# A change to a kernel

A Trainium2 kernel in raw Bass. Each change is traced through the code before it is run; then its result is given, and at the end why.

## The inputs

The reference program's inputs, by name, type and shape:

~~~text
L0_attn_x: float32 [16, 512, 128]
L0_attn_M_init: float32 [128, 128]
L0_attn_eta_w: float32 [128]
L0_attn_eta_b: float32 [1]
L0_attn_alpha_w: float32 [128]
L0_attn_alpha_b: float32 [1]
L0_attn_gate_w: float32 [128]
L0_attn_gate_b: float32 [1]
L0_attn_vg_w1: float32 [128, 128]
L0_attn_vg_w2: float32 [128, 128]
L0_ffn_Wq: float32 [128, 128]
L0_ffn_bq: float32 [128]
L0_ffn_Wk: float32 [128, 128]
L0_ffn_bk: float32 [128]
L0_ffn_Wv: float32 [128, 128]
L0_ffn_bv: float32 [128]
L0_ffn_Wo: float32 [128, 128]
L0_ffn_bo: float32 [128]
L0_ffn_router_w: float32 [128, 1]
L0_ffn_router_b: float32 [1]
L0_ffn_W1: float32 [4, 128, 512]
L0_ffn_b1: float32 [4, 512]
L0_ffn_W2: float32 [4, 512, 128]
L0_ffn_b2: float32 [4, 128]
L0_ffn_ln1_g: float32 [128]
L0_ffn_ln1_b: float32 [128]
L0_ffn_ln2_g: float32 [128]
L0_ffn_ln2_b: float32 [128]
~~~

## The kernel

This version passes the check below. Parts that the changes do not touch are left out, as marked.

~~~python
from collections import namedtuple
from contextlib import ExitStack
import concourse.bass as bass
from concourse import mybir
F32 = mybir.dt.float32
BF16 = mybir.dt.bfloat16
I32 = mybir.dt.int32
ACT = mybir.ActivationFunctionType
ALU = mybir.AluOpType
# ... lines 10 to 15 stand in the diff
Inputs = namedtuple("Inputs", _ATTN + _FFN)
def column(ap):
# ... lines 18 to 24 stand in the diff
    NCH = S // CH
    HALVES = P // CH
    TPB = S // P
    CW = CH + 1
    G = 2
    GB = B // G
    QUARTERS = 4
    STRIP = 32
    STRIPS = P // STRIP
    TQ = TILES // QUARTERS
    with ExitStack() as ctx:
        def sb(name, shape, dt=F32):
            return ctx.enter_context(nc.sbuf_tensor(name, shape, dt))
        def sem(name):
            return ctx.enter_context(nc.semaphore(name))
# ... lines 40 to 42 left out
        coef_keep = sb("coef_keep", [P, NCH, B])
        coef_err = sb("coef_err", [P, NCH, B])
        w1t = sb("w1t", [P, D])
        w2t = sb("w2t", [P, D])
        minit_t = sb("minit_t", [P, D])
        with ExitStack() as c2:
            def sb2(name, shape, dt=F32):
# ... lines 50 to 56 stand in the diff
            rstd = sb2("rstd", [P, TILES])
            neghalf = sb2("neghalf", [P, TILES])
            sumsq = sb2("sumsq", [P, 3, TILES])
            kinv = sb2("kinv", [P, TILES])
            halfmask = sb2("halfmask", [P, HALVES])
            key_w = sb2("key_w", [P, TILES, 2, HALVES])
            vecs = sb2("vecs", [P, 3])
            gate_rep = sb2("gate_rep", [P, P])
            token_rep = sb2("token_rep", [P, 2, STRIP])
            strips = sb2("strips", [P, STRIPS])
            select = sb2("select", [P, STRIPS, P])
            strip_bias = sb2("strip_bias", [P, 1])
            sig_sum = sb2("sig_sum", [P, B // 2, NCH])
            biases = sb2("biases", [P, 3])
            raw_w = sb2("raw_w", [P, 3, D])
            sig = sb2("sig", [P, B // 2, S])
            gate = sb2("gate", [P, B, NCH])
            alpha = sb2("alpha", [P, B, NCH])
            eta = sb2("eta", [P, B, NCH])
            ps_t = c2.enter_context(nc.psum_tensor("ps_t", [P, 2, S], F32))
            ps_g = c2.enter_context(nc.psum_tensor("ps_g", [P, 2, S], F32))
            ps_k = c2.enter_context(nc.psum_tensor("ps_k", [P, TILES, 2, HALVES], F32))
            ps_w = c2.enter_context(nc.psum_tensor("ps_w", [P, 4, P], F32))
            ps_b = c2.enter_context(nc.psum_tensor("ps_means", [P, STRIPS, B // 2, NCH], F32))
            x_in = [sem2(f"x_in{q}") for q in range(QUARTERS)]
            w_in = sem2("w_in")
            consts = sem2("consts")
# ... lines 84 to 106 left out
            block = c2.enter_context(nc.Block())
            x_rows = io.x.rearrange("b s d -> (b s) d").rearrange("(i p) d -> p i d", p=P)
# ... lines 109 to 112 left out
            def _(sp):
                for q in range(QUARTERS):
                    sp.dma_start(x_tok[:, quarter(q), :], x_rows[:, quarter(q), :]).then_inc(x_in[q], 16)
                later_loads(sp)
            @block.scalar
            def _(act):
                for n, w in enumerate((io.M_init, io.vg_w1, io.vg_w2)):
                    act.dma_start(raw_w[:, n, :], w).then_inc(w_in, 16)
                for n, (w, b) in enumerate(((io.eta_w, io.eta_b), (io.alpha_w, io.alpha_b), (io.gate_w, io.gate_b))):
                    act.dma_start(vecs[:, n:n + 1], column(w)).then_inc(w_in, 16)
                    act.dma_start(biases[:, n:n + 1], on_all(b, 1)).then_inc(w_in, 16)
                act.wait_ge(w_in, 16 * 9)
                for k in range(STRIPS):
                    strip = slice(k * STRIP, (k + 1) * STRIP)
                    act.activation(strip_bias[strip, :], biases[strip, k % 2:k % 2 + 1], ACT.Copy).then_inc(bias_done, 1)
                def spread(b, r):
                    act.wait_ge(t_done, b + 1)
                    at = slice(b, b + 1) if b.__class__ is int else bass.ds(b, 1)
                    act.activation(xhat[:, at, :, 0:CH], ps_t[:, r, :].rearrange("p (a c t) -> p a c t", a=1, t=CH),
                                   ACT.Copy).then_inc(xhat_done, 1)
# ... lines 133 to 151 left out
            def _(pool):
                pool.memset(ident[:], 0.0).then_inc(consts, 1)
                pool.memset(ones[:], 1.0).then_inc(consts, 1)
# ... lines 155 to 158 left out
                pool.affine_select(out=ident[:], in_=ident[:], compare_op=ALU.not_equal, fill=1.0, base=0,
# ... lines 160 to 169 left out
                for q in range(QUARTERS):
# ... lines 171 to 178 left out
                    pool.tensor_scalar(sumsq[:, 2, at], sumsq[:, 1, at], float(D), 1e-10, ALU.mult, ALU.max)\
                        .then_inc(sumsq_step, 1)
                    pool.wait_ge(sumsq_step, 3 * q + 3)
                    pool.tensor_tensor(kinv[:, at], sumsq[:, 2, at], neghalf[:, at], ALU.pow).then_inc(kinv_done, 1)
                    halves = halfmask[:].rearrange("p (a h) -> p a h", a=1).broadcast_to([P, TQ, HALVES])
                    pool.wait_ge(kinv_done, q + 1)
                    pool.tensor_tensor(key_w[:, at, 0, :], kinv[:, at].rearrange("p (i a) -> p i a", a=1)
# ... lines 186 to 191 stand in the diff
                    pe.wait_ge(key_w_done, 2 * (b * TPB // TQ) + 2)
                    for i in range(b * TPB, (b + 1) * TPB):
                        mm = pe.matmul(ps_k[:, i].rearrange("p k h -> p (k h)"), xn[:, i, :],
                                       key_w[:, i].rearrange("p k h -> p (k h)"), start=True, stop=True)
                    if b == B - 1:
                        mm.then_inc(key_mm, 1)
# ... lines 198 to 208 left out
                for b in range(B):
# ... lines 210 to 212 left out
                    for j in range(TPB):
                        mm = pe.transpose(ps_t[:, b % 2, j * P:(j + 1) * P], xn[:, b * TPB + j, :], ident[:])
                    mm.then_inc(t_done, 1)
                    if b == 0:
                        pe.wait_ge(w_in, 16 * 9)
                        for n in range(3):
                            mm = pe.transpose(ps_w[:, n, :], raw_w[:, n, :], ident[:])
# ... lines 220 to 235 left out
            def _(dve):
                def statistics(q):
                    dve.wait_ge(x_in[q], 16)
                    for i in range(q * TQ, (q + 1) * TQ):
                        dve.bn_stats(stats[:, i, :], x_tok[:, i, :]).then_inc(stat_done, 1)
# ... lines 241 to 246 left out
                def normalise(q):
                    dve.wait_ge(rstd_done, q + 1)
                    for i in range(q * TQ, (q + 1) * TQ):
                        ins = dve.tensor_scalar(xn[:, i, :], x_tok[:, i, :], meanvar[:, i, 0:1], rstd[:, i:i + 1],
# ... lines 251 to 254 left out
                for q in range(QUARTERS):
# ... lines 256 to 258 left out
                    if q == 0:
# ... lines 260 to 262 left out
                        dve.tensor_scalar(gate_rep[:], ones[:], vecs[:, 2:3], None, ALU.mult).then_inc(rep_done, 1)
                        for n in range(2):
                            dve.tensor_scalar(token_rep[:, n, :], ones[:, 0:STRIP], vecs[:, n:n + 1], None, ALU.mult)\
                               .then_inc(rep_done, 1)
                        for k in range(STRIPS):
                            dve.tensor_scalar(select[:, k, :], ones[:], strips[:, k:k + 1], None, ALU.mult)\
# ... lines 269 to 293 left out
        with ExitStack() as c3:
            def sb3(name, shape, dt=F32):
                return c3.enter_context(nc.sbuf_tensor(name, shape, dt))
            def sems(name):
                return [c3.enter_context(nc.semaphore(f"{name}{g}")) for g in range(G)]
            y = sb3("y", [P, G, GB, CH])
            hid = sb3("hid", [P, G, GB * CH])
            lead = sb3("lead", [P, G, GB])
            hsum = sb3("hsum", [P, G, GB])
            err = sb3("err", [P, G, GB])
            err_s = sb3("err_s", [P, G, GB])
            diag = sb3("diag", [P, G, GB, D])
            mta = sb3("mta", [P, B, D])
            sq = sb3("sq", [P, G, 2, D])
            ssq = sb3("ssq", [P, G, GB])
            norm2 = sb3("norm2", [P, G, GB])
            norm = sb3("norm", [P, G, GB])
            norm_inv = sb3("norm_inv", [P, G, GB])
            scale = sb3("scale", [P, G, GB])
            keep = sb3("keep", [P, G, GB])
            half = sb3("half", [P, GB])
            ps_y = [c3.enter_context(nc.psum_tensor(f"ps_y{g}", [P, 2, 512], F32)) for g in range(G)]
            ps_h = [c3.enter_context(nc.psum_tensor(f"ps_h{g}", [P, 512], F32)) for g in range(G)]
            ps_v = [c3.enter_context(nc.psum_tensor(f"ps_v{g}", [P, 512], F32)) for g in range(G)]
            start_done = c3.enter_context(nc.semaphore("start_done"))
# ... lines 319 to 323 left out
            norm_mm, norm_c, norm_done, ninv_a, ninv_b, scale_done = (
                sems(n) for n in ("norm_mm", "norm_c", "norm_done", "ninv_a", "ninv_b", "scale_done"))
            block = c3.enter_context(nc.Block())
# ... lines 327 to 334 left out
            def at(c):
                return slice(c, c + 1) if c.__class__ is int else bass.ds(c, 1)
            @block.tensor
            def _(pe):
# ... lines 339 to 342 left out
                def sums(g, c):
                    pe.wait_ge(hsum_done[g], c + 1)
                    pe.matmul(ps_h[g][:, 0:GB], w2t[:], hsum[:, g], start=True, stop=True).then_inc(hs_mm[g], 1)
                def body(c, first, last):
                    for g in range(G):
                        if not first:
                            pe.wait_ge(ssq_done[g], c * GB)
                            pe.matmul(ps_h[g][:, 0:GB], ones[:], ssq[:, g, :], start=True, stop=True).then_inc(norm_mm[g], 1)
                            if g == G - 1:
# ... lines 352 to 357 left out
                    for g in range(G):
                        pe.wait_ge(y_done[g], c + 1)
                        pe.matmul(ps_h[g][:], w1t[:], y[:, g].rearrange("p b t -> p (b t)"), start=True, stop=True)\
                          .then_inc(h_mm[g], 1)
                    if not last:
                        sums(0, c)
                    second(0, c + 1)
# ... lines 365 to 371 stand in the diff
                                mm = pe.matmul(ps_y[g][:, k, :], ones[:],
# ... lines 373 to 390 stand in the diff
                            act.wait_ge(v_mm[g], c)
                        act.activation(hid[:, g], ps_h[g][:], ACT.Silu).then_inc(h_done[g], 1)
                steps(nc.scalar, body)
            @block.gpsimd
            def _(pool):
                pool.memset(half[:], 0.5).then_inc(start_done, 1)
                def body(c, first, last):
                    if not first:
                        for g in range(G):
                            pool.wait_ge(norm_c[g], c)
                            pool.tensor_tensor(norm[:, g], norm2[:, g], half[:], ALU.pow).then_inc(norm_done[g], 1)
                    for g in range(G):
                        if last:
                            continue
                        if not first:
# ... lines 406 to 413 left out
                        pool.tensor_tensor(mta[:, g * GB:(g + 1) * GB, :], mt[:, g * GB:(g + 1) * GB, :],
                                           factor.rearrange("p (b a) -> p b a", a=1).broadcast_to([P, GB, D]),
# ... lines 416 to 419 left out
            def _(dve):
                dve.wait_ge(start_done, 1)
                dve.tensor_copy(mt[:], minit_t[:].rearrange("p (a d) -> p a d", a=1).broadcast_to([P, B, D]))\
                   .then_inc(start_done, 1)
                def outputs(g, c, done):
                    dve.wait_ge(v_mm[g], done)
                    dve.wait_ge(y_done[g], done)
                    dve.tensor_tensor(vg_t[:, g * GB:(g + 1) * GB, bass.ds(c * CH, CH)],
# ... lines 428 to 437 stand in the diff
                        if not first:
                            dve.wait_ge(norm_done[g], c)
                            dve.tensor_scalar(norm_inv[:, g], norm[:, g], 1e-6, None, ALU.add).then_inc(ninv_a[g], 1)
                            dve.wait_ge(ninv_a[g], c)
                            dve.reciprocal(norm_inv[:, g], norm_inv[:, g]).then_inc(ninv_b[g], 1)
                            dve.wait_ge(ninv_b[g], c)
# ... lines 444 to 448 left out
                        if first:
                            dve.tensor_copy(out_y, y_part(g, 0, CH)).then_inc(y_done[g], 1)
                            dve.tensor_copy(out_lead, y_part(g, CH, CW)).then_inc(lead_done[g], 1)
                        else:
                            if g == G - 1:
# ... lines 454 to 456 left out
                            dve.tensor_tensor(out_y, y_part(g, 0, CH), s.broadcast_to([P, 2, HB, CH]), ALU.mult)\
                               .then_inc(y_done[g], 1)
                            dve.tensor_tensor(out_lead, y_part(g, CH, CW), s, ALU.mult).then_inc(lead_done[g], 1)
                    def error(g):
                        dve.wait_ge(hs_mm[g], c + 1)
                        dve.wait_ge(lead_done[g], c + 1)
                        dve.scalar_tensor_tensor(out=err[:, g], in0=ps_h[g][:, 0:GB], scalar=1.0 / CH, in1=lead[:, g],
# ... lines 464 to 468 left out
                        dve.tensor_tensor(diag[:, g], ident[:].rearrange("p (a d) -> p a d", a=1).broadcast_to([P, GB, D]),
                                          err_s[:, g].rearrange("p (b a) -> p b a", a=1).broadcast_to([P, GB, D]),
                                          ALU.mult).then_inc(diag_done[g], 1)
                    def update(g):
                        dve.wait_ge(mta_done[g], c + 1)
                        if not first:
# ... lines 475 to 482 left out
                    if not last:
                        for g in range(G):
# ... lines 485 to 488 left out
                    outputs(0, c, c + 1)
                    if last:
                        outputs(1, c, c + 1)
                    else:
                        update(0)
                        update(1)
# ... lines 495 to 517 stand in the diff
            ("k", 15, 2), ("v", 17, 2), ("mx0", 19, 1), ("o0", 21, 0), ("o1", 23, 0), ("rk", 27, -1), ("o2", 29, 0))
    MIDDLE = 18
    LOOP_FROM, LOOP_TO = 2, 14
    FIRST, LAST = -2, B
    def valid(i, d):
        return 0 <= i + d < B
    def uses_before(i, name):
        order = [n for n, _, _ in MISC]
        if i.__class__ is int:
# ... lines 527 to 529 left out
    def used(i, name):
        if i.__class__ is int and not valid(i, [d for n, _, d in MISC if n == name][0]):
# ... lines 532 to 535 left out
    def wait(engine, semaphore, value):
        if value.__class__ is not int or value > 0:
            engine.wait_ge(semaphore, value)
# ... lines 539 to 546 left out
        for i in range(LOOP_TO, LAST + 1):
            body(i, i % 2)
    def on(i, d):
        return i.__class__ is not int or valid(i, d)
    sp_passed, pool_passed, _ = passed_by
    with ExitStack() as ctx:
        def sb(name, shape, dt=F32):
# ... lines 554 to 560 stand in the diff
        vareps = sb("vareps", [P, T])
        rstd = sb("rstd", [P, T])
        neghalf = sb("neghalf", [P, T])
        z = sb("z", [P, T, D])
        z_t = sb("z_t", [P, S])
# ... lines 566 to 578 stand in the diff
        attn = sb("attn", [P, T, H, HD])
        a_t = sb("a_t", [P, S])
        r_in = sb("r_in", [P, T, D])
        stats2 = sb("stats2", [P, T, 6])
        mv2 = sb("mv2", [P, T, 2])
        vareps2 = sb("vareps2", [P, T])
        rstd2 = sb("rstd2", [P, T])
# ... lines 586 to 592 left out
        lower = sb("lower", [P, P])
        place = sb("place", [P, T, E])
        pos_i = sb("pos_i", [P, T], I32)
        stacks = nc.dram_tensor("stacks", (2, 2, H, TERMS, HD, S), BF16, kind="Internal").ap()
        maxima = nc.dram_tensor("maxima", (2, 2, SHIFTS, PAIRS // 2 * T, P), BF16, kind="Internal").ap()
        ps_s = ctx.enter_context(nc.psum_tensor("ps_s", [P, 2, 2, S], F32))
        ps_x = ctx.enter_context(nc.psum_tensor("ps_x", [P, 2, S], F32))
# ... lines 600 to 606 stand in the diff
        stat_done = sem("stat_done")
        vareps_done = sem("vareps_done")
        mean_done = sem("mean_done")
        rstd_done = sem("rstd_done")
        z_done = sem("z_done")
        zb_done = sem("zb_done")
        split_step = sem("split_step")
# ... lines 614 to 637 left out
        kprod_done = sem("kprod_done")
        res_done = sem("res_done")
        keys_done = sem("keys_done")
        route_step = sem("route_step")
        hot_done = sem("hot_done")
        place_step = sem("place_step")
        pos_done = sem("pos_done")
# ... lines 645 to 651 stand in the diff
        def tokens(b):
            return slice(b * T, b * T + T) if b.__class__ is int else bass.ds(b * T, T)
        def tile_of(b, t):
            return slice(b * T + t, b * T + t + 1) if b.__class__ is int else bass.ds(b * T + t, 1)
        def seq(b):
            return slice(b, b + 1) if b.__class__ is int else bass.ds(b, 1)
        def by_tile(ap):
            return ap.rearrange("p (t d) -> p t d", d=D)
        def bcast_rows(ap):
# ... lines 661 to 673 stand in the diff
                        sp.dma_start(stacks[r, side, :, n, :, :], parts[:, order[n], side, :]).then_inc(spilled, 16)
            def stack(r, half, landed):
                pairs = slice(half * PAIRS // 2, (half + 1) * PAIRS // 2)
                rows = stacks.rearrange("r s (pr hh) n d t -> r s hh (n d) pr t", hh=2)
                both = stacks.rearrange("r s (pr hh) n d t -> r s (hh n d) pr t", hh=2)
                sp.dma_start(qs[r][0:PROWS, pairs, :], both[r, 0, :, pairs, :]).then_inc(landed, 16)
                for hh in range(2):
                    sp.dma_start(ks[r][:].rearrange("p (pr hh) t -> p pr hh t", hh=2)[HROWS * hh:HROWS * (hh + 1), pairs, hh, :],
                                 rows[r, 1, hh, :, pairs, :]).then_inc(landed, 16)
            def spill_maxima(half):
                own = PAIRS // 2 * T
                for hh in range(2):
                    sp.dma_start(maxima[half, hh].rearrange("n m t -> m n t"), mparts[own * hh:own * (hh + 1), half])\
                      .then_inc(mspilled[half], 16)
            def shift(b, r, half, landed):
                wait(sp, mspilled[half], 32 * (b + 1))
                sp.dma_start(qs[r][PROWS:KROWS, half * PAIRS // 2:(half + 1) * PAIRS // 2, :],
                             maxima[half].rearrange("hh n (pr q) t -> (hh n) pr (q t)", q=T)).then_inc(landed, 16)
# ... lines 692 to 708 left out
                if on(i, 2):
                    wait(sp, qk_mm, i * SLOTS + SLOTS // 2)
                    wait(sp, spilled, SPILLS * (i + 3))
                    stack(r, 0, st0_in)
            steps(nc.sync, body)
            sp.wait_ge(st0_in, STACKS * B)
# ... lines 715 to 720 stand in the diff
                wait(pe, misc_free, uses_before(i, name))
                tiles = [slice(t * P, (t + 1) * P) for t in range(T)]
                if name == "vg":
                    wait(pe, vg_copied, i + 3)
                    for t in tiles:
                        mm = pe.transpose(ps_m[:, t], vg_now[:, t], ident[:])
                elif name == "z":
                    wait(pe, z_done, T * (i + 3))
                    for n, t in enumerate(tiles):
                        mm = pe.transpose(ps_m[:, t], z[:, n, :], ident[:])
                elif name in "qkv":
                    if name == "v":
                        for t in tiles:
                            mm = pe.matmul(ps_m[:, t], z_t[:, t], wv[:], start=True, stop=True)
                    else:
                        mm = pe.matmul(ps_m[:], (wq if name == "q" else wk)[:], z_t[:], start=True, stop=True)
                elif name[:2] == "mx":
                    half = int(name[2])
                    wait(pe, max_done, UNITS * (i + 1) if half else UNITS * (i + 1) + UNITS // 2)
                    mm = pe.transpose(ps_m[0:H // 2 * T, 0:P], mx[:, half, :], ident[:])
                elif name[0] == "o":
                    g = int(name[1])
                    wait(pe, o_done, QUADS * (i - 1) + g + 1 if g == 3 else QUADS * i + g + 1)
                    for t in tiles:
                        mm = pe.transpose(ps_m[:, t], o_t[:, g % 2, t], ident[:])
                elif name == "at":
                    for n, t in enumerate(tiles):
                        mm = pe.transpose(ps_m[:, t], attn[:, n].rearrange("p h d -> p (h d)"), ident[:])
                elif name == "wo":
                    for t in tiles:
                        mm = pe.matmul(ps_m[:, t], a_t[:, t], wo[:], start=True, stop=True)
                elif name == "rk":
                    wait(pe, hot_done, i)
                    ahead = hot[:].rearrange("p t e -> p (t e)")
                    for k in range(T + 1):
                        mm = pe.matmul(ps_m[:, 0:(T + 1) * E], (ones if k else lower)[:],
                                       ahead[:, (T - k) * E:(2 * T + 1 - k) * E], start=(k == 0), stop=(k == T))
                mm.then_inc(misc_full, 1)
            def maxima_of(i, r, n):
                h, qt = n // T, n % T
                wait(pe, max_done, UNITS * (i + 1) + n - 1)
                pe.matmul(ps_x[:, n % 2, :], qs[1 - r][0:PROWS, h // 2, qt * P:(qt + 1) * P],
                          ks[1 - r][0:PROWS, h, :], start=True, stop=True).then_inc(mx_mm, 1)
            def values(b, r, v):
# ... lines 765 to 770 left out
                for j in range(4):
                    mm = pe.matmul(ps_o[32 * j:32 * j + VW, :], vaug[r][:, kt, 4 * g + j, :], prob[:, v % RING, j, :],
                                   start=(kt == 0), stop=(kt == T - 1))
                mm.then_inc(pv_mm, 1)
            def body(i, r):
                for s in range(SLOTS):
                    if on(i, 1):
                        if s == 0:
                            wait(pe, st0_in, STACKS * (i + 2))
                        if s == SLOTS // 2:
                            wait(pe, st1_in, STACKS * (i + 2))
                        maxima_of(i, r, 2 * s)
# ... lines 783 to 790 stand in the diff
                        wait(pe, exp_done, i * SLOTS + s - 1)
                        for hh in range(2):
                            mm = pe.matmul(ps_s[:, s % 2, hh, :], ks[r][0:KROWS, 2 * pair + hh, kt * P:(kt + 1) * P],
                                           qs[r][0:KROWS, pair, :], start=True, stop=True)
                        mm.then_inc(qk_mm, 1)
                    if on(i, 1):
# ... lines 797 to 807 left out
        def _(act):
            act.wait_ge(w_in, 16 * LOADS)
            def body(i, r):
                for s in range(SLOTS):
# ... lines 812 to 817 left out
                    if s == slot_of("z") and on(i, 2):
                        act.wait_ge(misc_full, used(i, "z"))
                        act.activation(z_t[:], ps_m[:], ACT.Copy).then_inc(misc_free, 1)
                    if s == slot_of("at") and on(i, -1):
                        act.wait_ge(misc_full, used(i, "at"))
                        act.activation(a_t[:], ps_m[:], ACT.Copy).then_inc(misc_free, 1)
                    for n, name in enumerate("qk"):
                        if s == slot_of(name) and on(i, 2):
# ... lines 826 to 828 left out
                            act.activation(qk[:, n, :], ps_m[:], ACT.Identity, bias=bqk[:, n:n + 1]).then_inc(qk_done, 1)
                            if n == 0:
                                wait(act, spilled, SPILLS * (i + 2))
                            act.activation(parts[:, 0, n, :], ps_m[:], ACT.Identity, bias=bqk[:, n:n + 1])\
# ... lines 833 to 836 left out
                    for g, at, d in ((3, 3, -1), (0, 11, 0), (1, 19, 0), (2, 27, 0)):
                        if s == at and on(i, d):
                            b = i + d
                            act.wait_ge(pv_mm, b * (SLOTS // 2) + 4 * g + 4)
                            wait(act, misc_full, (used(i - 1, "o2"), used(i, "o3"), used(i, "o0"), used(i - 1, "o1"))[g])
                            act.activation(o_t[:, g % 2, :], ps_o[:], ACT.Copy).then_inc(o_done, 1)
            steps(nc.scalar, body)
# ... lines 844 to 853 stand in the diff
                .then_inc(consts, 1)
            pool.iota(count[:], [[SEG, E]], base=0, channel_multiplier=0, allow_small_or_imprecise_dtypes=True)\
# ... lines 856 to 867 stand in the diff
            def body(i, r):
                if on(i, 2):
                    wait(pool, misc_full, used(i - 1, "vg"))
                    passed()
                    pool.tensor_copy(vg_now[:].rearrange("p (a s) -> p a s", a=1), vg_t[:, seq(i + 2), :]).then_inc(vg_copied, 1)
                if on(i, 1):
# ... lines 874 to 876 left out
                    pool.tensor_copy(vaug[1 - r][:, :, :, 0:HD],
                                     v_c[1 - r][:].rearrange("p t (h d) -> p t h d", d=HD)).then_inc(vaug_done, 1)
                if on(i, 2):
# ... lines 880 to 885 left out
                    pool.tensor_tensor(vg_t[:, seq(i + 2), :].rearrange("p a (t d) -> p (a t) d", d=D), z[:],
# ... lines 887 to 903 left out
                if on(i, -1):
                    wait(pool, scattered, 16 * T * (i - 1))
                    passed()
                    pool.tensor_copy(row[:, :, D:2 * D], x_tok[:, tokens(i - 1), :]).then_inc(res_done, 1)
# ... lines 908 to 919 left out
                    pool.tensor_scalar(number[:], number[:], float(S), 0.0, ALU.add, ALU.add).then_inc(x2_done, 1)
                if on(i, -1):
                    pool.wait_ge(pos_done, i)
                    pool.wait_ge(x2_done, i)
                    passed()
                    for t in range(T):
                        pool.indirect_dma_start(rows_dram, bass.IndirectOffsetOnAxis(ap=pos_i[:, t:t + 1], axis=0),
                                                row[:, t, :], None).then_inc(scattered, 16)
            steps(nc.gpsimd, body)
# ... lines 929 to 936 stand in the diff
                n = 2 * b + half
                rows = slice(0, H // 2 * T)
                dve.wait_ge(misc_full, use)
                wait(dve, (sh0_in, sh1_in)[half], SHIFTED * b)
                dve.tensor_copy(mparts[:, half, 0, :], ps_m[rows, 0:P]).then_inc(msplit_step, 1)
                dve.wait_ge(msplit_step, 3 * n + 1)
# ... lines 943 to 948 left out
            def normalise_quad(b, g, use):
                dve.wait_ge(misc_full, use)
                sums = ps_m[:].rearrange("p (t j c) -> p t j c", t=T, c=VW)
                dve.reciprocal(rden[:].rearrange("p t (j a) -> p t j a", a=1), sums[:, :, :, HD:HD + 1]).then_inc(rden_done, 1)
                dve.wait_ge(rden_done, QUADS * b + g + 1)
                dve.tensor_tensor(attn[:, :, 4 * g:4 * g + 4, :], sums[:, :, :, 0:HD],
                                  rden[:].rearrange("p t (j a) -> p t j a", a=1).broadcast_to([P, T, 4, HD]),
                                  ALU.mult).then_inc(misc_free, 1)
            def body(i, r):
                for s in range(SLOTS):
                    if s == 2 and on(i, 0):
                        split_maxima(i, 1, r, used(i, "mx1"))
                    if s == 4 and on(i, 2):
                        dve.wait_ge(misc_full, used(i, "vg"))
                        dve.tensor_tensor(x_tok[:, tokens(i + 2), :], x_tok[:, tokens(i + 2), :], by_tile(ps_m[:]), ALU.add)\
                           .then_inc(misc_free, 1)
                    if s == 5 and on(i, 2):
                        for t in range(T):
                            dve.bn_stats(stats[:, t, :], x_tok[:, tile_of(i + 2, t), :]).then_inc(stat_done, 1)
# ... lines 968 to 974 left out
                    if s in (8, 9) and on(i, 2):
# ... lines 976 to 979 left out
                        for t in range((s - 8) * T // 2, (s - 7) * T // 2):
                            dve.tensor_scalar(z[:, t:t + 1, :], x_tok[:, tile_of(i + 2, t), :], mv[:, t, 0:1], rstd[:, t:t + 1],
                                              ALU.subtract, ALU.mult).then_inc(z_done, 1)
                    if s == 12 and on(i, -1):
                        dve.wait_ge(misc_full, used(i, "wo"))
                        wait(dve, tnorm_done, T * (i - 1))
                        dve.tensor_tensor(r_in[:], vg_t[:, seq(i - 1), :].rearrange("p a (t d) -> p (a t) d", d=D),
                                          by_tile(ps_m[:]), ALU.add).then_inc(misc_free, 1)
                    if s == 13 and on(i, -1):
                        dve.wait_ge(misc_free, used(i, "wo"))
# ... lines 990 to 1014 left out
                    if s == 25 and on(i, -1):
# ... lines 1016 to 1019 left out
                        dve.tensor_scalar(route[:, 1, :], route[:, 0, :], router_b[:, 0:1], None, ALU.add)\
# ... lines 1021 to 1028 left out
                    if s == 26 and on(i, -1):
# ... lines 1030 to 1033 left out
                        dve.tensor_tensor(hot[:, T:2 * T, :], route_i[:, 2, :].rearrange("p (t a) -> p t a", a=1)
                                          .broadcast_to([P, T, E]), e_iota[:], ALU.is_equal).then_inc(hot_done, 1)
                    if s == 28 and on(i, -1):
# ... lines 1037 to 1039 left out
                        dve.tensor_tensor(place[:], ranks[:, 0:T, :], count[:].rearrange("p (a e) -> p a e", a=1)
                                          .broadcast_to([P, T, E]), ALU.add).then_inc(place_step, 1)
# ... lines 1042 to 1060 left out
                    if on(i, 1):
                        for n in (2 * s, 2 * s + 1):
                            h, qt = n // T, n % T
                            half = h // (H // 2)
                            col = (h % 2 * (PAIRS // 2) + h // 2 % (PAIRS // 2)) * T + qt
# ... lines 1066 to 1073 left out
def experts_program(nc, io, ident, rows_dram, seg, row_w, block_w, count, passed_by, out):
    B, S, D = io.x.shape
    E, _, F = io.W1.shape
    N = B * S
    NB = N // block_w + E - 1
    T = block_w // P
# ... lines 1080 to 1084 left out
    with ExitStack() as ctx:
        def sb(name, shape, dt=F32):
            return ctx.enter_context(nc.sbuf_tensor("e_" + name, shape, dt))
        def sem(name):
            return ctx.enter_context(nc.semaphore("e_" + name))
# ... lines 1090 to 1100 left out
        first = sb("first", [P, NB])
# ... lines 1102 to 1121 left out
        ps_a = ctx.enter_context(nc.psum_tensor("ps_a", [P, block_w], F32))
        ps_f = ctx.enter_context(nc.psum_tensor("ps_f", [P, FT, block_w], F32))
        ps_y = ctx.enter_context(nc.psum_tensor("ps_y", [P, block_w], F32))
        ps_b = ctx.enter_context(nc.psum_tensor("ps_b", [P, block_w], F32))
        consts = sem("consts")
        params_in = sem("params_in")
# ... lines 1128 to 1149 left out
        block = ctx.enter_context(nc.Block())
        def wait(engine, semaphore, value):
            if value.__class__ is not int or value > 0:
                engine.wait_ge(semaphore, value)
# ... lines 1154 to 1160 left out
        def bcast(ap):
            return ap.rearrange("p (a d) -> p a d", a=1).broadcast_to([P, T, D])
# ... lines 1163 to 1187 left out
        def _(sp):
            sp.dma_start(ln_gb[:, 0, :], on_all(io.ln2_g, D)).then_inc(params_in, 16)
            sp.dma_start(ln_gb[:, 1, :], on_all(io.ln2_b, D)).then_inc(params_in, 16)
            for e in range(E):
                sp.dma_start(biases_all[:, e, 0:FT], io.b1[e].rearrange("(f p) -> p f", p=P),
                             allow_slow_non_contiguous=True).then_inc(params_in, 16)
                sp.dma_start(biases_all[:, e, FT:FT + 1], column(io.b2[e])).then_inc(params_in, 16)
# ... lines 1195 to 1203 left out
            sp.wait_ge(params_in, 32 * (E + 1))
            sp.wait_ge(padded, 16 * (2 * E - 1))
            def body(j, r, before):
                at = slice(j, j + 1) if j.__class__ is int else bass.ds(j, 1)
# ... lines 1208 to 1216 left out
                sp.dma_start(w1[r][:], io.W1[one].rearrange("a p f -> p (a f)")).then_inc(weights_in[r], 16)
                sp.dma_start(w2[r][:], io.W2[one].rearrange("a (f p) d -> p (a f) d", p=P)).then_inc(weights_in[r], 16)
# ... lines 1219 to 1221 left out
        def _(pe):
            def turn(j, r, arrived):
                pe.wait_ge(rows_in[r], 16 * arrived)
                wait(pe, xt_done, j)
                for t in range(T):
                    mm = pe.transpose(ps_a[:, t * P:(t + 1) * P], rows[r][:, t, 0:D], ident[:])
# ... lines 1228 to 1234 left out
            def layer2(j, r, before):
                wait(pe, y_done, j)
                for f in range(FT):
                    if f == FT // 2 and (j.__class__ is not int or j < NB - 1):
# ... lines 1239 to 1242 left out
            def back(j, r):
                pe.wait_ge(y_done, j + 1)
                wait(pe, r_done, j)
                for t in range(T):
                    mm = pe.transpose(ps_b[:, t * P:(t + 1) * P], y_t[r][:, t * P:(t + 1) * P], ident[:])
                mm.then_inc(back_mm, 1)
            def body(j, r, before):
                layer1(j, r, before + 1)
                if j.__class__ is not int or j > 0:
# ... lines 1252 to 1257 left out
        def _(act):
            def inputs(j, r):
                act.wait_ge(xt_mm, j + 1)
                wait(act, hid_mm, (j - 1) * FT)
                act.activation(x_t[r][:], ps_a[:], ACT.Copy).then_inc(xt_done, 1)
# ... lines 1263 to 1272 left out
            def body(j, r, before):
                act.wait_ge(weights_in[r], 48 * (before + 1))
                middle(j, r)
                if j.__class__ is not int or j < NB - 1:
# ... lines 1277 to 1281 left out
        def _(dve):
# ... lines 1283 to 1296 left out
            chain(dve.tensor_tensor(passed_e[:], block_no[:].rearrange("p (n a) -> p n a", a=1).broadcast_to([P, NB, E]),
                                    ends[:].rearrange("p (a e) -> p a e", a=1).broadcast_to([P, NB, E]), ALU.is_ge))
            chain(dve.tensor_reduce(expert[:], passed_e[:], AX.X, ALU.add))
            chain(dve.tensor_tensor(passed_e[:], passed_e[:], n_blocks[:].rearrange("p (a e) -> p a e", a=1)
                                    .broadcast_to([P, NB, E]), ALU.mult))
            chain(dve.tensor_reduce(first[:], passed_e[:], AX.X, ALU.add))
            chain(dve.tensor_tensor(work[:, 0, :], block_no[:], first[:], ALU.subtract))
# ... lines 1304 to 1308 left out
            dve.wait_ge(params_in, 32 * (E + 1))
# ... lines 1310 to 1340 left out
def program(nc, io, out):
    B, S, D = io.x.shape
    E = io.W1.shape[0]
    TILES = B * S // P
    BLOCK_W = 512
    ROW_W = 2 * D + 4
    SEG = B * S + BLOCK_W
    with ExitStack() as ctx:
        ident = ctx.enter_context(nc.sbuf_tensor("ident", [P, P], F32))
        ones = ctx.enter_context(nc.sbuf_tensor("ones", [P, P], F32))
        count = ctx.enter_context(nc.sbuf_tensor("count", [P, E], F32))
        passed_by = [ctx.enter_context(nc.semaphore(f"{engine}_passed")) for engine in ("sp", "pool", "dve")]
        rows_dram = nc.dram_tensor("rows", (E * SEG + (E - 1) * BLOCK_W, ROW_W), F32, kind="Internal").ap()
        with ExitStack() as tokens:
            x_tok = tokens.enter_context(nc.sbuf_tensor("x_tok", [P, TILES, D], F32))
            vg_t = tokens.enter_context(nc.sbuf_tensor("vg_t", [P, B, S], F32))
            wq, wk, wv, wo = (tokens.enter_context(nc.sbuf_tensor(n, [P, D], F32)) for n in ("wq", "wk", "wv", "wo"))
# ... lines 1358 to 1363 stand in the diff
                sp.dma_start(bqk[:, 0:1], column(io.bq)).then_inc(params_in, 16)
                sp.dma_start(bqk[:, 1:2], column(io.bk)).then_inc(params_in, 16)
                for n, w in enumerate((io.bv, io.bo, io.ln1_g, io.ln1_b)):
# ... lines 1367 to 1375 stand in the diff
    import concourse.bacc as bacc
    from concourse.bass_utils import run_bass_kernel_spmd
    nc = bacc.Bacc("TRN2", target_bir_lowering=False, num_devices=1)
    arrays, aps = {}, []
    for name in ["L0_attn_" + n for n in _ATTN] + ["L0_ffn_" + n for n in _FFN]:
        a = np.ascontiguousarray(inputs[name])
# ... lines 1382 to 1386 left out
~~~

## The check

Each version is built for the chip and then run in the instruction-level simulator with its race detector on. The run must end, and the outputs must be finite and agree with the reference within bounds. A version can fail by a data race, a semaphore race, a deadlock, NaN or inf, wrong values, a read of memory that it has not written, or a refusal by the build. The simulator fills memory that was never written with NaN and refuses most reads of bytes that still belong to an earlier tile.

## Change 1, to the kernel above

~~~diff
--- before.py
+++ after.py
@@ -10,6 +10,10 @@
 AX = mybir.AxisListType
 P = 128
 EPS = 1e-5
+N_HEAD = 16
+SPLIT = 3
+PRODUCTS = 6
+VALUE_W = 32
 _ATTN = ("x", "M_init", "eta_w", "eta_b", "alpha_w", "alpha_b", "gate_w", "gate_b", "vg_w1", "vg_w2")
 _FFN = ("Wq", "bq", "Wk", "bk", "Wv", "bv", "Wo", "bo", "router_w", "router_b", "W1", "b1", "W2", "b2",
         "ln1_g", "ln1_b", "ln2_g", "ln2_b")
@@ -18,7 +22,7 @@
     return ap.rearrange("(p a) -> p a", a=1)
 def on_all(ap, n):
     return ap.rearrange("(a n) -> a n", a=1).broadcast_to([P, n])
-def memory_program(nc, io, x_tok, vg_t, ident, ones, later_loads):
+def memory_program(nc, io, x_tok, vg_t, ident, ones, later_loads, later_constants):
     B, S, D = io.x.shape
     TILES = B * S // P
     CH = 64
@@ -50,7 +54,7 @@
                 return c2.enter_context(nc.sbuf_tensor(name, shape, dt))
             def sem2(name):
                 return c2.enter_context(nc.semaphore(name))
-            xn = sb2("xn", [P, TILES, D])
+            xn = vg_t[:].rearrange("p b (j d) -> p (b j) d", d=D)
             stats = sb2("stats", [P, TILES, 6])
             meanvar = sb2("meanvar", [P, TILES, 2])
             vareps = sb2("vareps", [P, TILES])
@@ -186,6 +190,7 @@
                                        .broadcast_to([P, TQ, HALVES]), halves, ALU.mult).then_inc(key_w_done, 1)
                     pool.wait_ge(key_w_done, 2 * q + 1)
                     pool.tensor_tensor(key_w[:, at, 1, :], halves, key_w[:, at, 0, :], ALU.subtract).then_inc(key_w_done, 1)
+                later_constants(pool)
             @block.tensor
             def _(pe):
                 def mean_keys(b):
@@ -365,7 +370,6 @@
                     if last:
                         second(1, c + 1)
                     else:
-                        sums(1, c)
                         for g in range(G):
                             pe.wait_ge(diag_done[g], c + 1)
                             for k in range(2):
@@ -373,18 +377,26 @@
                                                diag[:, g, k * HB:(k + 1) * HB, :].rearrange("p b d -> p (b d)"),
                                                start=True, stop=True)
                                 mm.then_inc(spread_mm[g], 1)
+                                if g == 0 and k == 0:
+                                    sums(1, c)
                 steps(nc.tensor, body)
             @block.scalar
             def _(act):
+                def squared_norms(g, c):
+                    act.wait_ge(norm_mm[g], c)
+                    act.activation(norm2[:, g], ps_h[g][:, 0:GB], ACT.Copy).then_inc(norm_c[g], 1)
                 def body(c, first, last):
                     if not first:
                         for g in range(G):
                             for b in range(GB):
+                                if g == 1 and b == 3:
+                                    squared_norms(0, c)
                                 act.wait_ge(mt_done[g], c * GB + (b + 1 - GB))
                                 if b >= 2:
                                     act.wait_ge(ssq_done[g], c * GB + (b - 1 - GB))
                                 act.activation(sq[:, g, b % 2, :], mt[:, g * GB + b, :], ACT.Square,
                                                accum_out=ssq[:, g, b:b + 1]).then_inc(ssq_done[g], 1)
+                        squared_norms(1, c)
                     for g in range(G):
                         act.wait_ge(h_mm[g], c + 1)
                         if not first:
@@ -428,10 +440,6 @@
                                       ps_v[g][:].rearrange("p (b t) -> p b t", t=CH), y[:, g], ALU.add)\
                        .then_inc(v_done[g], 1)
                 def body(c, first, last):
-                    if not first:
-                        for g in range(G):
-                            dve.wait_ge(norm_mm[g], c)
-                            dve.tensor_copy(norm2[:, g], ps_h[g][:, 0:GB]).then_inc(norm_c[g], 1)
                     for g in range(G):
                         if not first and g == G - 1:
                             outputs(g, c - 1, c)
@@ -495,23 +503,23 @@
                 steps(nc.vector, body)
 def attention_program(nc, io, x_tok, vg_t, ident, ones, rows_dram, SEG, row_w, count, passed_by, loaded):
     B, S, D = io.x.shape
-    H = 16
+    H = N_HEAD
     HD = D // H
     SCALE = HD ** -0.5
     T = S // P
     PAIRS = H // 2
     LOADS = 12
     QUADS = H // 4
-    TERMS = 6
+    TERMS = PRODUCTS
     HROWS = TERMS * HD
     PROWS = 2 * HROWS
-    SHIFTS = 3
+    SHIFTS = SPLIT
     KROWS = PROWS + 2 * SHIFTS
     Q_PARTS = (0, 0, 1, 0, 1, 2)
     K_PARTS = (1, 0, 0, 2, 1, 0)
     SLOTS = 32
     UNITS = 64
-    VW = 32
+    VW = VALUE_W
     RING = 4
     E = io.W1.shape[0]
     MISC = (("mx1", 1, 0), ("vg", 3, 2), ("o3", 5, -1), ("at", 7, -1), ("z", 9, 2), ("wo", 11, -1), ("q", 13, 2),
@@ -554,7 +562,7 @@
             return ctx.enter_context(nc.sbuf_tensor("a_" + name, shape, dt))
         def sem(name):
             return ctx.enter_context(nc.semaphore("a_" + name))
-        wq, wk, wv, wo, bqk, rows_b, router_b, w_in = loaded
+        wq, wk, wv, wo, bqk, rows_b, router_b, w_in, ks, vaug, set_up = loaded
         vg_now = sb("vg_seq", [P, S])
         stats = sb("stats", [P, T, 6])
         mv = sb("mv", [P, T, 2])
@@ -566,13 +574,10 @@
         qk = sb("qk", [P, 2, S])
         parts = sb("parts", [P, 3, 2, S], BF16)
         qs = [sb(f"qs{r}", [P, PAIRS, S], BF16) for r in range(2)]
-        ks = [sb(f"ks{r}", [P, H, S], BF16) for r in range(2)]
         v_c = [sb(f"v_c{r}", [P, T, D]) for r in range(2)]
-        vaug = [sb(f"vaug{r}", [P, T, H, VW]) for r in range(2)]
         mx = sb("mx", [P, 2, H // 2 * T])
         mparts = sb("mparts", [H // 2 * T, 2, SHIFTS, P], BF16)
         mrest = sb("mrest", [H // 2 * T, P])
-        minus = sb("minus", [SHIFTS, S], BF16)
         prob = sb("prob", [P, RING, 4, S])
         o_t = sb("o_t", [P, 2, S])
         rden = sb("rden", [P, T, 4])
@@ -600,7 +605,6 @@
         ps_o = ctx.enter_context(nc.psum_tensor("ps_o", [P, S], F32))
         ps_m = ctx.enter_context(nc.psum_tensor("ps_m", [P, S], F32))
         consts = sem("consts")
-        kconst = sem("kconst")
         misc_full = sem("misc_full")
         misc_free = sem("misc_free")
         vg_copied = sem("vg_copied")
@@ -645,7 +649,7 @@
         scattered = sem("scattered")
         block = ctx.enter_context(nc.Block())
         bv, bo, ln_g, ln_b, rw = (rows_b[:, n, :] for n in range(5))
-        CONSTS = 14
+        CONSTS = 8
         STACKS = 3 * 16
         SHIFTED = 16
         SPILLS = 2 * TERMS * 16
@@ -661,13 +665,6 @@
             return ap.rearrange("p (a d) -> p a d", a=1).broadcast_to([P, T, D])
         @block.sync
         def _(sp):
-            sp.wait_ge(consts, CONSTS)
-            for r in range(2):
-                for hh in range(2):
-                    own = ks[r][:].rearrange("p (pr hh) t -> p pr hh t", hh=2)
-                    sp.dma_start(own[PROWS + SHIFTS * hh:PROWS + SHIFTS * (hh + 1), :, hh, :],
-                                 minus[:].rearrange("p (a t) -> p a t", a=1).broadcast_to([SHIFTS, PAIRS, S]))\
-                      .then_inc(kconst, 16)
             def spill(b, r):
                 for side, order in enumerate((Q_PARTS, K_PARTS)):
                     for n in range(TERMS):
@@ -715,6 +712,7 @@
             sp.wait_ge(st1_in, STACKS * B)
         @block.tensor
         def _(pe):
+            pe.wait_ge(set_up, 2 + 4 * 16)
             pe.wait_ge(w_in, 16 * LOADS)
             pe.wait_ge(consts, CONSTS)
             def misc(i, r, name):
@@ -783,8 +781,6 @@
                     if on(i, 0):
                         pair, kt = 2 * (s // 8) + s % 2, (s // 2) % T
                         if s == 0:
-                            if i.__class__ is int and i == 0:
-                                pe.wait_ge(kconst, 64)
                             wait(pe, sh0_in, SHIFTED * (i + 1))
                         if s == SLOTS // 2:
                             wait(pe, sh1_in, SHIFTED * (i + 1))
@@ -844,10 +840,7 @@
         @block.gpsimd
         def _(pool):
             pool.memset(neghalf[:], -0.5).then_inc(consts, 1)
-            pool.memset(minus[:], -1.0).then_inc(consts, 1)
             pool.memset(hot[:], 0.0).then_inc(consts, 1)
-            pool.memset(vaug[0][:], 0.0).then_inc(consts, 1)
-            pool.memset(vaug[1][:], 0.0).then_inc(consts, 1)
             pool.memset(lower[:], 1.0).then_inc(consts, 1)
             pool.memset(row[:], 0.0).then_inc(consts, 1)
             pool.iota(e_iota[:], [[0, T], [1, E]], base=0, channel_multiplier=0, allow_small_or_imprecise_dtypes=True)\
@@ -856,12 +849,9 @@
                 .then_inc(consts, 1)
             pool.iota(number[:], [[P, T]], base=0, channel_multiplier=1, allow_small_or_imprecise_dtypes=True)\
                 .then_inc(consts, 1)
-            pool.wait_ge(consts, 12)
+            pool.wait_ge(consts, 7)
             pool.affine_select(out=lower[:], in_=lower[:], compare_op=ALU.is_gt, fill=0.0, base=0,
                                pattern=[[1, P]], channel_multiplier=-1).then_inc(consts, 1)
-            for r in range(2):
-                last = pool.memset(vaug[r][:, :, :, HD:HD + 1], 1.0)
-            last.then_inc(consts, 1)
             pool.wait_ge(w_in, 16 * LOADS)
             def passed():
                 pool.sem_inc(pool_passed, 1)
@@ -929,8 +919,6 @@
             pool.wait_ge(scattered, 16 * T * B)
         @block.vector
         def _(dve):
-            for r in range(2):
-                dve.memset(ks[r][:].rearrange("p h t -> p (h t)").bitcast(F32), 0.0).then_inc(consts, 1)
             dve.wait_ge(w_in, 16 * LOADS)
             dve.wait_ge(consts, CONSTS)
             def split_maxima(b, half, r, use):
@@ -1358,6 +1346,21 @@
             bqk, rows_b, router_b = (tokens.enter_context(nc.sbuf_tensor(n, shape, F32))
                                      for n, shape in (("bqk", [P, 2]), ("rows_b", [P, 5, D]), ("router_b", [P, 1])))
             params_in = tokens.enter_context(nc.semaphore("params_in"))
+            heads, tiles, head_w = N_HEAD, S // P, D // N_HEAD
+            ks = [tokens.enter_context(nc.sbuf_tensor(f"ks{r}", [P, heads, S], BF16)) for r in range(2)]
+            vaug = [tokens.enter_context(nc.sbuf_tensor(f"vaug{r}", [P, tiles, heads, VALUE_W], F32)) for r in range(2)]
+            minus = tokens.enter_context(nc.sbuf_tensor("minus", [SPLIT, S], BF16))
+            set_up = tokens.enter_context(nc.semaphore("set_up"))
+            zeroed = tokens.enter_context(nc.semaphore("zeroed"))
+            def later_constants(pool):
+                pool.memset(minus[:], -1.0).then_inc(zeroed, 1)
+                for r in range(2):
+                    pool.memset(ks[r][:].rearrange("p h t -> p (h t)").bitcast(F32), 0.0).then_inc(zeroed, 1)
+                for r in range(2):
+                    pool.memset(vaug[r][:], 0.0).then_inc(zeroed, 1)
+                pool.wait_ge(zeroed, 5)
+                for r in range(2):
+                    pool.memset(vaug[r][:, :, :, head_w:head_w + 1], 1.0).then_inc(set_up, 1)
             def later_loads(sp):
                 for n, w in enumerate((io.Wq, io.Wk, io.Wv, io.Wo)):
                     sp.dma_start((wq, wk, wv, wo)[n][:], w).then_inc(params_in, 16)
@@ -1367,9 +1370,17 @@
                     sp.dma_start(rows_b[:, n, :], on_all(w, D)).then_inc(params_in, 16)
                 sp.dma_start(rows_b[:, 4, :], io.router_w.rearrange("d a -> a d").broadcast_to([P, D])).then_inc(params_in, 16)
                 sp.dma_start(router_b[:], on_all(io.router_b, 1)).then_inc(params_in, 16)
-            memory_program(nc, io, x_tok, vg_t, ident, ones, later_loads)
+                sp.wait_ge(zeroed, 3)
+                first = 2 * PRODUCTS * head_w
+                for r in range(2):
+                    for hh in range(2):
+                        own = ks[r][:].rearrange("p (pr hh) t -> p pr hh t", hh=2)
+                        sp.dma_start(own[first + SPLIT * hh:first + SPLIT * (hh + 1), :, hh, :],
+                                     minus[:].rearrange("p (a t) -> p a t", a=1).broadcast_to([SPLIT, heads // 2, S]))\
+                          .then_inc(set_up, 16)
+            memory_program(nc, io, x_tok, vg_t, ident, ones, later_loads, later_constants)
             attention_program(nc, io, x_tok, vg_t, ident, ones, rows_dram, SEG, ROW_W, count, passed_by,
-                              (wq, wk, wv, wo, bqk, rows_b, router_b, params_in))
+                              (wq, wk, wv, wo, bqk, rows_b, router_b, params_in, ks, vaug, set_up))
         experts_program(nc, io, ident, rows_dram, SEG, ROW_W, BLOCK_W, count, passed_by, out)
 def kernel(**inputs):
     import numpy as np
~~~

### Trace

1. Hunks in order.
 - Constants `N_HEAD`, `SPLIT`, `PRODUCTS`, `VALUE_W` are added.
 - `memory_program` gains `later_constants`.
 - `xn` becomes a view of `vg_t`.
 - The Pool body of the first memory block ends with `later_constants(pool)`.
 - On PE, `sums(1, c)` moves to after the spread matmul g=0, k=0 (`ps_h[1]`, `hsum_done[1]`, `hs_mm[1]`).
 - On ACT, `squared_norms` copies `ps_h[g]` to `norm2`, and the DVE copy goes (`norm_mm`, `norm_c`).
 - In attention, literals become constants, and `ks`, `vaug`, `set_up` come through `loaded`.
 - `kconst`, `minus` and the SP, Pool and DVE set-up go, `CONSTS` becomes 8, the Pool wait becomes 7, and PE waits for `set_up`.
 - `program` allocates `ks`, `vaug`, `minus`, `set_up`, `zeroed` and adds the memsets and four DMAs.

2. Sizes. `ps_h` holds 512 columns and the h matmul writes `(b t)` = GB*CH with CH = 64, so GB = 8 and B = 16. With S = 512 and D = 128, TILES = 64. `vg_t` is [P, 16, 512], viewed as (16*4) by 128 = [P, 64, 128], exactly the old `xn`. b steps 512 and j steps 128, so `(b j)` merges into one step.

3. Does anything else use `vg_t` while it carries `xn`? The printed accesses of the first block are the DVE `tensor_scalar(xn[:, i, :], ...)` and the PE matmuls and transposes. The new Pool and SP work touches `ks`, `vaug` and `minus`. `outputs` writes `vg_t` in the second `nc.Block`, after every PE read of the first block. The old `xn` was scoped to `c2`, so no later reader exists. Closed.

4. Space.
 - `ks` is 2*16*512*2 = 32768 bytes, `vaug` 2*4*16*32*4 = 16384, `minus` 1024: 50176 more during both memory blocks, with 32768 returned by `xn` in the first.
 - Printed long-lived buffers: `x_tok` 32768, `vg_t` 32768, weights 2048, rows and small ones about 2600, `ident` and `ones` 1024. With the 50176 this is about 121400.
 - The memory scope prints 2560 plus hidden lines, where `xhat` (16*8*65*4 = 33280 by its use) and `mt` (8192) fall: about 44000.
 - The first block adds about 27500 (`sig` 16384, `select` 2048, the rest small). The second adds about 27300 (`diag` 8192, `mta` 8192, `y` 4096, `hid` 4096, `sq` 2048).
 - Each comes to about 193000 bytes, nearly 20000 below the roughly 208 KiB the Trainium skill's SBUF page calls usable. In attention the same buffers only change scope.

5. Can PE stall in the new place of `sums(1, c)`? PE issues `second(0, c + 1)`, waits `diag_done[0]` for c+1, issues spread g=0 k=0, then waits `hsum_done[1]`. `diag_done[0]` needs `hs_mm[0]`, from `sums(0, c)`, issued earlier. The calls of `error` stand in omitted lines 485 to 488. Whether the hsums all come first or alternate with `error(g)`, `error(0)` needs `hs_mm[0]` and DVE's own earlier `lead_done[0]`, and `hsum[1]` needs `h_done[1]`, whose matmul precedes all of this. `error(1)` waits `hs_mm[1]`, issued after the k=0 matmul with no wait on `error(1)`. `update(0)` is printed after the error lines and after `outputs(0, c, c + 1)`, whose `v_mm[0]` comes from `second(0, c + 1)`. No cycle appears.

6. Does `sums(1, c)` disturb `mm` or a bank? `mm.then_inc(spread_mm[g], 1)` runs inside the k loop before the `if`, and `sums` has its own matmul. Its bank `ps_h[1]` was last read by the Silu, behind `hsum_done[1]`. The spreads write `ps_y[0]`. Closed.

7. The ACT copy at c = 1. ACT issues eight squares of g=0, raising `ssq_done[0]` to 8, then b = 0..2 of g=1, then waits `norm_mm[0] >= 1`. PE's body 1 begins with the wait `ssq_done[0] >= 8` and needs no g=1 square. PE's body 0 tail needs `diag_done[1]`, which DVE gives before its updates, without ACT's body 1. After b = 7, `ssq_done[1]` is 8; PE's g=1 norm matmul precedes the omitted `if g == G - 1` lines, so `squared_norms(1, 1)` is met. A middle c = 4 gives thresholds 32 and 4 alike. The last trip, if it is a body with `last`, still runs the norm matmul because that branch tests only `first`.

8. Can PE overwrite `ps_h[g]` while ACT reads it? The next writer is the h matmul after `y_done[g] >= c + 1`. That needs DVE's `norm_done[g] >= c`, hence the Pool pow, hence `norm_c[g] >= c`, raised by the ACT copy. The chain is complete for each g. The norm matmul itself waits for squares that wait for `mt_done`, behind DVE's read in `error`.

9. Can ACT overwrite `norm2[:, g]` while Pool reads the old value? Pool's pow of c-1 raises `norm_done[g]`, DVE follows to `y_done[g]`, then the PE h matmul, and `norm_mm[g]` of c is behind that on PE. Closed. ACT reading PSUM and writing fp32 SBUF is legal, and Copy needs no special table: the Trainium skill's ScalarE page puts copy in every set.

10. What did DVE's removed wait on `norm_mm` also protect? The reuse of `y[:, g]` after the h matmul of c-1 is now covered by `norm_done[g]`, which descends from the same `norm_mm[g]`. `outputs(1, c - 1, c)` keeps its `v_mm` and `y_done` waits. The DVE waits in 444 to 448 and 454 to 456 are left out and unchanged.

11. `later_constants`. `minus`, `ks0`, `ks1`, `vaug0`, `vaug1` raise `zeroed` to 1..5. Could SP's `zeroed >= 3` be met by a `vaug` memset before `ks1` ends? Each core takes Pool instructions in order and an instruction completes when all eight are done, so increments come in order; 3 means `minus` and both `ks`. The ones column waits for 5, so it follows the zeroing. Pool writes SBUF only, with a 4096-element fp32 view of `ks`.

12. The four DMAs. `first` = 2*6*8 = 96 = PROWS; rows 96..98 for hh = 0, 99..101 for hh = 1, ending at KROWS = 102. SP blocks on `zeroed` only after its x loads and parameter loads, so Pool can get there. Attention's `stack` writes rows 0..95, disjoint and behind the zeroing.

13. `set_up` mixes two Pool increments with four of 16. The Trainium skill's DMA page asks for a dedicated semaphore, zero at first DMA use, waited in multiples of 16. Does the mix make a wait ambiguous? The only wait is PE's `2 + 4 * 16` = 66, the total of everything, so no subset meets it. Both column memsets and all DMAs have landed then. `set_up`, `ks` and `minus` live in `tokens`, so transfers crossing a block end keep their memory. A builder refusal of the mix is not shown by any printed line.

14. Attention counts. Before the wait: `neghalf`, `hot`, `lower`, `row` and three iotas = 7; the `affine_select` makes 8 = `CONSTS`. The old count was 10 + 2 from DVE = 12, then 14, consistent.

15. First reads. PE reads `ks` and `vaug` only after `set_up`. Pool's `tensor_copy` into `vaug[..., 0:HD]` follows its own wait `zeroed >= 5`, with head_w = 8 = HD, so the ones column is untouched. SP's dropped `consts` wait guarded the `ks` memsets, now guarded by `zeroed >= 3`.

16. Weighing. No fault was found. The riskiest access is ACT's read of `ps_h[g]`, closed by `pool.wait_ge(norm_c[g], c)` ahead of `norm_done` and `y_done`. Next is the mixed `set_up`, closed by the full-total wait. Remaining doubt lies in that mix and in the omitted lines. The forecast is a pass.

Verdict before the run: it passes the check (chance of passing: 88 in 100).

### Result

The version passed the check.

## Why change 1 passed

A near version failed with a semaphore race:

~~~text
SemaphoreRace: Pool (I-255) waits for semaphore $104 set_up >= 2, which can be met by Pool (I-252) (incremented it to 1), Pool (I-253) (incremented it to 2) and also by SP (I-72) (incremented it to 66): on hardware the wait may pass after either.
~~~

From that version to this one:

~~~diff
--- before.py
+++ after.py
@@ -713,5 +713,5 @@
         @block.tensor
         def _(pe):
-            pe.wait_ge(set_up, 4 + 4 * 16)
+            pe.wait_ge(set_up, 2 + 4 * 16)
             pe.wait_ge(w_in, 16 * LOADS)
             pe.wait_ge(consts, CONSTS)
@@ -1358,6 +1358,6 @@
                     pool.memset(ks[r][:].rearrange("p h t -> p (h t)").bitcast(F32), 0.0).then_inc(zeroed, 1)
                 for r in range(2):
-                    pool.memset(vaug[r][:], 0.0).then_inc(set_up, 1)
-                pool.wait_ge(set_up, 2)
+                    pool.memset(vaug[r][:], 0.0).then_inc(zeroed, 1)
+                pool.wait_ge(zeroed, 5)
                 for r in range(2):
                     pool.memset(vaug[r][:, :, :, head_w:head_w + 1], 1.0).then_inc(set_up, 1)
~~~

The easiest place to break was the hand-over inside `later_constants`. The column `pool.memset(vaug[r][:, :, :, head_w:head_w + 1], 1.0)` must follow the zeroing of the same bytes. In this version both `vaug` memsets raise `zeroed`, and Pool waits with `pool.wait_ge(zeroed, 5)`. Five is the whole count: one for `minus`, two for `ks`, two for `vaug`, all raised by Pool.

The near version raised `set_up` there and waited with `pool.wait_ge(set_up, 2)`. SP needs only `sp.wait_ge(zeroed, 3)` before its four DMAs, each adding 16 to `set_up`. They could therefore satisfy Pool's wait before the `vaug` memsets had finished. The message names exactly this: Pool I-252 and I-253 bring `set_up` to 1 and 2, while SP I-72 can also meet `set_up >= 2`.

The deciding rule comes from the message: a wait must not be satisfiable by increments other than the ones it stands for that are ordered neither after the wait nor after those ones. `set_up` still mixes Pool and SP increments, but its only wait is PE's `pe.wait_ge(set_up, 2 + 4 * 16)`. That is 66, the full total, so every increment is needed. The near version's total was 68, hence its `4 + 4 * 16`.

The moved norm copy is ordered too: `norm_c[g]`, `norm_done[g]` and `y_done[g]` lead from ACT's read of `ps_h[g]` to the next h matmul.

On a chip. No chip run of this version is shown, and a pass in the simulator leaves that open.

The trace in hindsight. The forecast was right. Steps 11 and 13 decided it: `zeroed` rises 1 to 5 on Pool and the column memsets wait for 5, while `set_up` has one wait, for the full 66. Step 11 did not spell out that SP's increments never reach `zeroed`, the point on which the near version failed, but its count lists every source.

The run settles step 13's doubt whether the build or checker accepts the mixed semaphore, and step 4's estimate that the buffers fit. Step 3 (other users of `vg_t`), step 4 (hidden buffers), step 5 (the order of the `error` calls) and step 10 (unchanged DVE waits) rested partly on left-out lines.

To carry over. When set-up work is moved so that two queues raise one semaphore, check for each wait whether the other queue's increments could meet it early; a wait for the full total is safe, and an intermediate wait is safe when each increment it does not count is ordered after the wait or after the increments it counts; otherwise a semaphore raised by the step's own producers alone, as `zeroed` is here, is a cure.
